# A change to a kernel

A Trainium2 kernel in Tile. Each change is traced through the code before it is run; then its result is given, and at the end why.

## The inputs

The reference program's inputs, by name, type and shape:

~~~text
L0_attn_a_x: float32 [4, 512, 128]
L0_attn_a_W: float32 [400, 128]
L0_attn_b_Wi: float32 [128, 128]
L0_attn_b_Wf: float32 [128, 128]
L0_attn_b_Wg: float32 [128, 128]
L0_attn_b_conv_i: float32 [128, 4]
L0_attn_b_conv_f: float32 [128, 4]
L0_attn_b_g_norm_weight: float32 [128]
L0_attn_b_Wo: float32 [128, 128]
L0_ffn_gate_w: float32 [8, 128]
L0_ffn_expert_bias: float32 [8]
L0_ffn_w1: float32 [8, 128, 352]
L0_ffn_w2: float32 [8, 352, 128]
L0_ffn_w3: float32 [8, 128, 352]
~~~

## The kernel

This version passes the check below.

~~~python
from contextlib import ExitStack
import concourse.bass as bass
import concourse.tile as tile
from concourse import mybir
from concourse.masks import make_identity
from concourse._compat import with_exitstack
FP = mybir.dt.float32
BF = mybir.dt.bfloat16
I32 = mybir.dt.int32
AF = mybir.ActivationFunctionType
ALU = mybir.AluOpType
AX = mybir.AxisListType
PSUM = bass.MemoryType.PSUM
P = 128
LN_EPS = 1e-5
ATT_EPS = 1e-7
RMS_EPS = 1e-5
NEG = -30000.0
LOW = -3.0e38
@with_exitstack
def kernel_body(
    ctx: ExitStack,
    tc: tile.TileContext,
    x: bass.AP,
    W: bass.AP,
    Wi: bass.AP,
    Wf: bass.AP,
    Wg: bass.AP,
    conv_i: bass.AP,
    conv_f: bass.AP,
    g_norm: bass.AP,
    Wo: bass.AP,
    gate_w: bass.AP,
    expert_bias: bass.AP,
    w1: bass.AP,
    w2: bass.AP,
    w3: bass.AP,
    out: bass.AP,
):
    nc = tc.nc
    B, T, C = x.shape
    NB = T // P
    NH = W.shape[0] - 3 * C
    HS = C // NH
    HV = HS + 1
    NG = NH // 4
    NE, _, HID = w1.shape
    CK = conv_i.shape[1]
    FCH = [(f, min(P, HID - f)) for f in range(0, HID, P)]
    assert T == 4 * P and C == P and HS == 8
    const = ctx.enter_context(tc.tile_pool(name="const", bufs=1))
    resid = ctx.enter_context(tc.tile_pool(name="resid", bufs=2 * B))
    lnp = ctx.enter_context(tc.tile_pool(name="ln", bufs=2))
    xs = []
    for b in range(B):
        xb = resid.tile([P, NB, C], FP, tag="x", name=f"x0_{b}")
        nc.sync.dma_start(out=xb, in_=x[b].rearrange("(n p) c -> p n c", p=P))
        xs.append(xb)
    wnat = const.tile([P, 2 * NG + 2, C], FP, tag="wnat", name="wnat")
    nc.vector.memset(wnat, 0.0)
    for qk in range(2):
        rows = W[qk * C : (qk + 1) * C, :].rearrange("(g j d) c -> j d g c", j=4, d=HS)
        for j in range(4):
            nc.scalar.dma_start(
                out=wnat[32 * j : 32 * j + HS, qk * NG : (qk + 1) * NG, :], in_=rows[j]
            )
    nc.scalar.dma_start(out=wnat[:, 2 * NG, :], in_=W[2 * C : 3 * C, :])
    nc.scalar.dma_start(out=wnat[:NH, 2 * NG + 1, :], in_=W[3 * C : 3 * C + NH, :])
    gnat = const.tile([NE, C], FP, tag="gnat", name="gnat")
    nc.scalar.dma_start(out=gnat, in_=gate_w)
    bias8 = const.tile([P, NE], FP, tag="bias8", name="bias8")
    nc.scalar.dma_start(out=bias8, in_=expert_bias.partition_broadcast(P))
    w1s = const.tile([P, NE, HID], FP, tag="w1s", name="w1s")
    w3s = const.tile([P, NE, HID], FP, tag="w3s", name="w3s")
    w2s = const.tile([P, NE, len(FCH), C], FP, tag="w2s", name="w2s")
    nc.sync.dma_start(out=w1s, in_=w1.rearrange("e c f -> c e f"))
    nc.sync.dma_start(out=w3s, in_=w3.rearrange("e c f -> c e f"))
    for k, (f0, fn) in enumerate(FCH):
        nc.sync.dma_start(
            out=w2s[:fn, :, k, :], in_=w2[:, f0 : f0 + fn, :].rearrange("e f c -> f e c")
        )
    hw = const.tile([P, 4, C], FP, tag="hw", name="hw")
    for k, w in enumerate((Wi, Wf, Wg, Wo)):
        nc.sync.dma_start(out=hw[:, k, :], in_=w)
    cw = const.tile([P, 2, CK], FP, tag="cw", name="cw")
    nc.sync.dma_start(out=cw[:, 0, :], in_=conv_i)
    nc.sync.dma_start(out=cw[:, 1, :], in_=conv_f)
    gn = const.tile([P, 1], FP, tag="gn", name="gn")
    nc.sync.dma_start(out=gn, in_=g_norm.unsqueeze(1))
    ident = const.tile([P, P], FP, tag="ident", name="ident")
    make_identity(nc, ident)
    ones = const.tile([P, P], FP, tag="ones", name="ones")
    nc.gpsimd.memset(ones, 1.0)
    upto = const.tile([P, P], FP, tag="upto", name="upto")
    nc.gpsimd.affine_select(
        out=upto, in_=ones, pattern=[[1, P]], compare_op=ALU.is_ge, fill=0.0,
        base=0, channel_multiplier=-1,
    )
    after = const.tile([P, P], FP, tag="after", name="after")
    nc.gpsimd.affine_select(
        out=after, in_=ones, pattern=[[-1, P]], compare_op=ALU.is_gt, fill=0.0,
        base=0, channel_multiplier=1,
    )
    negm = const.tile([P, P], FP, tag="negm", name="negm")
    nc.vector.tensor_scalar(negm, upto, -NEG, NEG, ALU.mult, ALU.add)
    negm4 = const.tile([P, 4, P], BF, tag="negm4", name="negm4")
    nc.vector.tensor_copy(negm4, negm.unsqueeze(1).to_broadcast([P, 4, P]))
    identb = const.tile([P, P], BF, tag="identb", name="identb")
    nc.vector.tensor_copy(identb, ident)
    eps = const.tile([P, 1], FP, tag="eps", name="eps")
    nc.vector.memset(eps, LN_EPS)
    reps = const.tile([P, 1], FP, tag="reps", name="reps")
    nc.vector.memset(reps, RMS_EPS)
    aeps = const.tile([P, 1], FP, tag="aeps", name="aeps")
    nc.vector.memset(aeps, ATT_EPS)
    eidx = const.tile([P, NE], FP, tag="eidx", name="eidx")
    for e in range(NE):
        nc.gpsimd.memset(eidx[:, e : e + 1], float(e - NE))
    def center(xb, ss, nm):
        sm = lnp.tile([P, NB], FP, tag="ln_sm", name=f"sm_{nm}")
        nc.vector.tensor_reduce(sm, xb, AX.X, ALU.add)
        nc.vector.tensor_scalar_mul(sm, sm, 1.0 / C)
        xc = lnp.tile([P, NB, C], FP, tag="ln_xc", name=f"xc_{nm}", bufs=B)
        nc.vector.tensor_tensor(
            xc, xb, sm.unsqueeze(2).to_broadcast([P, NB, C]), ALU.subtract
        )
        sq = lnp.tile([P, NB, C], FP, tag="ln_sq", name=f"sq_{nm}")
        nc.scalar.activation(sq, xc, AF.Square)
        nc.vector.tensor_reduce(ss, sq, AX.X, ALU.add)
        return xc
    def inv_std(ss, n, nm):
        nc.scalar.activation(ss, ss, AF.Sqrt, bias=eps, scale=1.0 / C)
        nc.vector.reciprocal(ss, ss)
    def scaled(xc, rs, nm):
        xn = lnp.tile([P, NB, C], FP, tag="ln_xn", name=f"xn_{nm}")
        nc.vector.tensor_tensor(
            xn, xc, rs.unsqueeze(2).to_broadcast([P, NB, C]), ALU.mult
        )
        return xn
    def transposed(pool, tag, dst, xn, nm):
        ps = pool.tile([P, NB, C], FP, tag=tag, name=f"ps_{nm}")
        for n in range(NB):
            nc.tensor.transpose(ps[:, n, :], xn[:, n, :], ident)
        nc.scalar.copy(dst, ps.rearrange("p n c -> p (n c)"))
    def attention():
        ctx_a = ExitStack()
        ap1 = ctx_a.enter_context(tc.tile_pool(name="a1", bufs=1))
        ap2 = ctx_a.enter_context(tc.tile_pool(name="a2", bufs=2))
        ap3 = ctx_a.enter_context(tc.tile_pool(name="a3", bufs=3))
        ps_m = ctx_a.enter_context(tc.tile_pool(name="pa_m", bufs=2, space=PSUM))
        ps_s = ctx_a.enter_context(tc.tile_pool(name="pa_s", bufs=2, space=PSUM))
        ps_o = ctx_a.enter_context(tc.tile_pool(name="pa_o", bufs=1, space=PSUM))
        wT = ap1.tile([P, 2 * NG + 2, P], FP, tag="wT", name="wT")
        for k0 in range(0, 2 * NG + 2, 4):
            kn = min(4, 2 * NG + 2 - k0)
            pw = ps_m.tile([P, 4, P], FP, tag="m", name=f"pw_{k0}")
            for k in range(kn):
                nc.tensor.transpose(pw[:, k, :], wnat[:, k0 + k, :], ident)
            nc.vector.tensor_copy(wT[:, k0 : k0 + kn, :], pw[:, :kn, :])
        od = ps_o.tile([P, T], FP, tag="od", name="od")
        oo = ps_o.tile([P, (NB - 1) * P], FP, tag="oo", name="oo")
        nc.vector.memset(od, 0.0)
        nc.vector.memset(oo, 0.0)
        ss = ap1.tile([P, B, NB], FP, tag="ss", name="ss_a")
        xcs = [center(xs[b], ss[:, b, :], f"a{b}") for b in range(B)]
        inv_std(ss, B * NB, "a")
        xnT = []
        pr = ps_m.tile([P, B * NB, NH], FP, tag="m", name="pr")
        for b in range(B):
            xn = scaled(xcs[b], ss[:, b, :], f"a{b}")
            t = ap1.tile([P, T], FP, tag=f"xnT{b}", name=f"xnT_{b}")
            transposed(ps_s, "s", t, xn, f"a{b}")
            xnT.append(t)
            for n in range(NB):
                nc.tensor.matmul(
                    pr[:, b * NB + n, :], t[:, n * P : (n + 1) * P],
                    wT[:, 2 * NG + 1, :NH], start=True, stop=True,
                )
        lg = ap1.tile([P, B * NB, NH], FP, tag="lg", name="lg")
        rneg = ap1.tile([P, B * NB, NH], FP, tag="rneg", name="rneg")
        nc.vector.tensor_scalar(lg, pr, 0.0, None, ALU.min)
        nc.vector.scalar_tensor_tensor(rneg, lg, 2.0, pr, ALU.mult, ALU.subtract)
        nc.scalar.activation(rneg, rneg, AF.Exp)
        nc.scalar.activation(rneg, rneg, AF.Ln, bias=ones[:, 0:1])
        nc.vector.tensor_tensor(lg, lg, rneg, ALU.subtract)
        pairs = [(i, j) for i in range(1, NB) for j in range(i)]
        def per_batch(b):
            v = ap2.tile([P, NB, NH, HV], FP, tag="v", name=f"v_{b}")
            o = ap2.tile([P, len(pairs), NH, HV], FP, tag="vo", name=f"vo_{b}")
            nc.gpsimd.memset(v[:, :, :, HS:HV], 1.0)
            pv = ps_m.tile([P, NB, C], FP, tag="m", name=f"pv_{b}")
            for n in range(NB):
                nc.tensor.matmul(
                    pv[:, n, :], xnT[b][:, n * P : (n + 1) * P], wT[:, 2 * NG, :],
                    start=True, stop=True,
                )
            nc.scalar.copy(
                v.rearrange("p n h w -> p (n h) w")[:, :, 0:HS],
                pv.rearrange("p n (h d) -> p (n h) d", d=HS),
            )
            pe = ps_m.tile([P, NB - 1 + len(pairs), NH], FP, tag="m", name=f"pe_{b}")
            for i in range(1, NB):
                nc.tensor.matmul(
                    pe[:, i - 1, :], upto, lg[:, b * NB + i, :], start=True, stop=True
                )
            for k, (i, j) in enumerate(pairs):
                for m in range(j, i):
                    nc.tensor.matmul(
                        pe[:, NB - 1 + k, :], after if m == j else ones,
                        lg[:, b * NB + m, :], start=(m == j), stop=(m == i - 1),
                    )
            ab = ap2.tile([P, NB - 1 + len(pairs), NH], FP, tag="ab", name=f"ab_{b}")
            nc.scalar.activation(ab, pe, AF.Exp)
            for k, (i, j) in enumerate(pairs):
                nc.gpsimd.tensor_tensor(
                    o[:, k, :, :], v[:, j, :, :],
                    ab[:, NB - 1 + k, :].unsqueeze(2).to_broadcast([P, NH, HV]), ALU.mult,
                )
            yb = ap2.tile([P, NB, NH, HV], FP, tag="yb", name=f"yb_{b}")
            return v, o, ab, yb
        def absolute(dst, src):
            nc.vector.tensor_scalar(
                dst.bitcast(I32), src.bitcast(I32), 0x7FFFFFFF, None, ALU.bitwise_and
            )
        SLOT = (0, 0, 2, 1)
        def front(b, g):
            qk = []
            for w in range(2):
                pq = ps_m.tile([P, T], FP, tag="m", name=f"pq_{b}_{g}_{w}")
                nc.tensor.matmul(pq, wT[:, w * NG + g, :], xnT[b], start=True, stop=True)
                t = ap3.tile([P, T], FP, tag=f"qk{w}", name=f"qk_{b}_{g}_{w}")
                if w == 0:
                    nc.scalar.copy(t, pq)
                else:
                    nc.vector.tensor_copy(t, pq)
                qk.append(t)
            qT, kT = qk
            ea = ap2.tile([P, 4, P], FP, tag="ea", name=f"ea_{b}_{g}")
            eb = ap2.tile([P, 4, NB - 1, P], FP, tag="eb", name=f"eb_{b}_{g}")
            for i in range(NB):
                lm = ap3.tile([P, 4, P], FP, tag="lm", name=f"lm_{b}_{g}_{i}")
                nc.gpsimd.tensor_tensor(
                    lm, upto.unsqueeze(1).to_broadcast([P, 4, P]),
                    lg[:, b * NB + i, 4 * g : 4 * g + 4].unsqueeze(2).to_broadcast([P, 4, P]),
                    ALU.mult,
                )
                pd = ps_m.tile([P, 4, P], FP, tag="m", name=f"pd_{b}_{g}_{i}")
                nc.tensor.matmul(pd, after, lm, start=True, stop=False)
                nc.tensor.matmul(pd, identb, negm4, start=False, stop=True)
                nc.scalar.activation(ea if i == 0 else eb[:, :, SLOT[i], :], pd, AF.Exp)
            pas, pbs = [], []
            for pp in range(2):
                sa = ps_s.tile([P, 2, T], FP, tag="s", name=f"sa_{b}_{g}_{pp}")
                for u in range(2):
                    r = slice(32 * (2 * pp + u), 32 * (2 * pp + u) + HS)
                    nc.tensor.matmul(sa[:, u, :], kT[r, 0:P], qT[r, :], start=True, stop=True)
                pa = ap2.tile([P, 2, T], FP, tag=f"pa{pp}", name=f"pa_{b}_{g}_{pp}")
                absolute(pa, sa)
                nc.scalar.activation(pa, pa, AF.Square, bias=aeps)
                nc.gpsimd.tensor_tensor(
                    pa[:, :, 0:P], pa[:, :, 0:P], ea[:, 2 * pp : 2 * pp + 2, :], ALU.mult
                )
                pas.append(pa)
                for u in range(2):
                    hh = 2 * pp + u
                    r = slice(32 * hh, 32 * hh + HS)
                    sb = ps_s.tile([P, 2, T], FP, tag="s", name=f"sb_{b}_{g}_{hh}")
                    for bank, c0, s, t0, t1 in (
                        (0, 0, 1, 2, 4), (0, 256, 1, 1, 2), (1, 0, 3, 3, 4), (1, 128, 2, 2, 4),
                    ):
                        nc.tensor.matmul(
                            sb[:, bank, c0 : c0 + (t1 - t0) * P], kT[r, s * P : (s + 1) * P],
                            qT[r, t0 * P : t1 * P], start=True, stop=True,
                        )
                    pb = ap2.tile([P, 2, 384], FP, tag=f"pb{hh}", name=f"pb_{b}_{g}_{hh}")
                    absolute(pb, sb[:, :, 0:384])
                    nc.scalar.activation(pb, pb, AF.Square, bias=aeps)
                    diag = pb.rearrange("p a c -> p (a c)")[:, 256:640]
                    nc.gpsimd.tensor_tensor(
                        diag, diag, eb[:, hh, :, :].rearrange("p i t -> p (i t)"), ALU.mult
                    )
                    pbs.append(pb.rearrange("p a c -> p (a c)"))
            return pas, pbs
        PCOL = {(1, 1): 256, (2, 1): 0, (3, 1): 128, (2, 2): 512, (3, 2): 640, (3, 3): 384}
        def back(b, g, v, o, ab, yb, pas, pbs):
            for hh in range(4):
                h = 4 * g + hh
                rows = slice(32 * hh, 32 * hh + HV)
                def p_of(i, j):
                    if j == 0:
                        return pas[hh // 2][:, hh % 2, i * P : (i + 1) * P]
                    return pbs[hh][:, PCOL[i, j] : PCOL[i, j] + P]
                for i in range(NB):
                    cols = slice(i * P, (i + 1) * P)
                    nc.tensor.matmul(
                        od[rows, cols], v[:, i, h, :], p_of(i, i), start=True, stop=True
                    )
                for i in range(1, NB):
                    cols = slice((i - 1) * P, i * P)
                    for j in range(i):
                        nc.tensor.matmul(
                            oo[rows, cols], o[:, pairs.index((i, j)), h, :], p_of(i, j),
                            start=(j == 0), stop=(j == i - 1),
                        )
            ods = ap2.tile([P, T], FP, tag="ods", name=f"ods_{b}_{g}")
            nc.scalar.copy(ods, od)
            oos = ap2.tile([P, (NB - 1) * P], FP, tag="oos", name=f"oos_{b}_{g}")
            nc.vector.tensor_copy(oos, oo)
            to = ps_m.tile([P, NB - 1, 4, 32], FP, tag="m", name=f"to_{b}_{g}")
            for i in range(NB - 1):
                nc.tensor.transpose(
                    to[:, i, :, :].rearrange("p h w -> p (h w)"),
                    oos[:, i * P : (i + 1) * P], ident,
                )
            yo = ap2.tile([P, NB - 1, 4, HV], FP, tag="yo", name=f"yo_{b}_{g}")
            nc.vector.tensor_tensor(
                yo, to[:, :, :, 0:HV],
                ab[:, 0 : NB - 1, 4 * g : 4 * g + 4].unsqueeze(3).to_broadcast(
                    [P, NB - 1, 4, HV]
                ),
                ALU.mult,
            )
            td = ps_m.tile([P, NB, 4, 32], FP, tag="m", name=f"td_{b}_{g}")
            for i in range(NB):
                nc.tensor.transpose(
                    td[:, i, :, :].rearrange("p h w -> p (h w)"),
                    ods[:, i * P : (i + 1) * P], ident,
                )
            hs = slice(4 * g, 4 * g + 4)
            nc.vector.tensor_copy(yb[:, 0, hs, :], td[:, 0, :, 0:HV])
            nc.vector.tensor_tensor(yb[:, 1:, hs, :], td[:, 1:, :, 0:HV], yo, ALU.add)
        def finish(b, yb):
            rc = ap2.tile([P, NB * NH], FP, tag="rc", name=f"rc_{b}")
            y = yb.rearrange("p n h w -> p (n h) w")
            nc.vector.reciprocal(rc, y[:, :, HS])
            ym = ap2.tile([P, NB * NH, HS], FP, tag="ym", name=f"ym_{b}")
            nc.vector.tensor_tensor(
                ym, y[:, :, 0:HS], rc.unsqueeze(2).to_broadcast([P, NB * NH, HS]), ALU.mult
            )
            xb = resid.tile([P, NB, C], FP, tag="x", name=f"x1_{b}")
            nc.vector.tensor_tensor(
                xb.rearrange("p n (h d) -> p (n h) d", d=HS),
                xs[b].rearrange("p n (h d) -> p (n h) d", d=HS), ym, ALU.add,
            )
            xs[b] = xb
        pending = None
        def flush():
            b, g, made, pa, pb = pending
            back(b, g, *made, pa, pb)
            if g == NG - 1:
                finish(b, made[-1])
        for b in range(B):
            made = per_batch(b)
            for g in range(NG):
                pa, pb = front(b, g)
                if pending is not None:
                    flush()
                pending = (b, g, made, pa, pb)
        flush()
        ctx_a.close()
    def ffn(gen, store):
        ctx_f = ExitStack()
        fp1 = ctx_f.enter_context(tc.tile_pool(name=f"f1_{gen}", bufs=1))
        fp2 = ctx_f.enter_context(tc.tile_pool(name=f"f2_{gen}", bufs=2))
        fp3 = ctx_f.enter_context(tc.tile_pool(name=f"f3_{gen}", bufs=3))
        ps_m = ctx_f.enter_context(tc.tile_pool(name=f"pf_m{gen}", bufs=2, space=PSUM))
        ps_a = ctx_f.enter_context(tc.tile_pool(name=f"pf_a{gen}", bufs=2, space=PSUM))
        ps_o = ctx_f.enter_context(tc.tile_pool(name=f"pf_o{gen}", bufs=2, space=PSUM))
        gT = fp1.tile([P, NE], FP, tag="gT", name=f"gT_{gen}")
        pg = ps_m.tile([P, NE], FP, tag="m", name=f"pg_{gen}")
        nc.tensor.transpose(pg, gnat, ident[:NE, :NE])
        nc.vector.tensor_copy(gT, pg)
        def prep(b):
            nm = f"{gen}_{b}"
            ss = fp2.tile([P, NB], FP, tag="ss", name=f"ss_{nm}")
            xc = center(xs[b], ss, nm)
            inv_std(ss, NB, nm)
            xn = scaled(xc, ss, nm)
            xnT = fp2.tile([P, T], FP, tag="xnT", name=f"xnT_{nm}")
            transposed(ps_m, "m", xnT, xn, nm)
            pl = ps_m.tile([P, NB, NE], FP, tag="m", name=f"pl_{nm}")
            for n in range(NB):
                nc.tensor.matmul(
                    pl[:, n, :], xnT[:, n * P : (n + 1) * P], gT, start=True, stop=True
                )
            def small(tag):
                return fp2.tile([P, NB, NE], FP, tag=tag, name=f"{tag}_{nm}")
            def col(tag):
                return fp2.tile([P, NB], FP, tag=tag, name=f"{tag}_{nm}")
            def wide(c):
                return c.unsqueeze(2).to_broadcast([P, NB, NE])
            sc, key, hot1, hot2, tmp = (small(t) for t in ("sc", "key", "hot1", "hot2", "tmp"))
            mx = col("mx")
            nc.vector.tensor_reduce(mx, pl, AX.X, ALU.max)
            nc.vector.tensor_tensor(sc, pl, wide(mx), ALU.subtract)
            nc.scalar.activation(sc, sc, AF.Exp)
            nc.vector.tensor_reduce(mx, sc, AX.X, ALU.add)
            nc.vector.reciprocal(mx, mx)
            nc.vector.tensor_tensor(sc, sc, wide(mx), ALU.mult)
            nc.vector.tensor_tensor(
                key, sc, bias8.unsqueeze(1).to_broadcast([P, NB, NE]), ALU.add
            )
            ids = eidx.unsqueeze(1).to_broadcast([P, NB, NE])
            best = col("best")
            for k, hot in enumerate((hot1, hot2)):
                if k:
                    nc.vector.scalar_tensor_tensor(key, hot1, LOW, key, ALU.mult, ALU.add)
                nc.vector.tensor_reduce(best, key, AX.X, ALU.max)
                nc.vector.tensor_tensor(tmp, key, wide(best), ALU.is_equal)
                nc.vector.tensor_tensor(tmp, tmp, ids, ALU.mult)
                nc.vector.tensor_reduce(best, tmp, AX.X, ALU.min)
                nc.vector.tensor_tensor(hot, wide(best), ids, ALU.is_equal)
            nc.vector.tensor_tensor(hot1, hot1, hot2, ALU.add)
            nc.vector.tensor_tensor(sc, sc, hot1, ALU.mult)
            xsT = fp2.tile([P, NE, T], FP, tag="xsT", name=f"xsT_{nm}")
            for n in range(NB):
                dg = fp2.tile([P, NE, P], FP, tag="dg", name=f"dg_{nm}_{n}")
                nc.gpsimd.tensor_tensor(
                    dg, ident.unsqueeze(1).to_broadcast([P, NE, P]),
                    sc[:, n, :].unsqueeze(2).to_broadcast([P, NE, P]), ALU.mult,
                )
                for q in range(0, NE, 4):
                    px = ps_m.tile([P, 4, P], FP, tag="m", name=f"px_{nm}_{n}_{q}")
                    nc.tensor.matmul(px, xn[:, n, :], dg[:, q : q + 4, :], start=True, stop=True)
                    nc.vector.tensor_copy(xsT[:, q : q + 4, n * P : (n + 1) * P], px)
            return xsT
        def experts(b, xsT):
            nm = f"{gen}_{b}"
            po = ps_o.tile([P, T], FP, tag="o", name=f"po_{nm}")
            last = NE * len(FCH) - 1
            waiting = []
            def second():
                u, e, k, fn, h = waiting.pop(0)
                nc.tensor.matmul(
                    po, w2s[:fn, e, k, :], h[:fn, :], start=(u == 0), stop=(u == last)
                )
            for e in range(NE):
                for k, (f0, fn) in enumerate(FCH):
                    u = e * len(FCH) + k
                    a1 = ps_a.tile([P, T], FP, tag="a1", name=f"a1_{nm}_{u}")
                    nc.tensor.matmul(
                        a1[:fn, :], w1s[:, e, f0 : f0 + fn], xsT[:, e, :], start=True, stop=True
                    )
                    a3 = ps_a.tile([P, T], FP, tag="a3", name=f"a3_{nm}_{u}")
                    nc.tensor.matmul(
                        a3[:fn, :], w3s[:, e, f0 : f0 + fn], xsT[:, e, :], start=True, stop=True
                    )
                    sl = fp3.tile([P, T], FP, tag="sl", name=f"sl_{nm}_{u}")
                    nc.scalar.activation(sl[:fn, :], a1[:fn, :], AF.Silu)
                    h = fp3.tile([P, T], FP, tag="h", name=f"h_{nm}_{u}")
                    nc.vector.tensor_tensor(h[:fn, :], sl[:fn, :], a3[:fn, :], ALU.mult)
                    waiting.append((u, e, k, fn, h))
                    if len(waiting) > 1:
                        second()
            second()
            ot = fp2.tile([P, T], FP, tag="ot", name=f"ot_{nm}")
            nc.scalar.copy(ot, po)
            pt = ps_m.tile([P, NB, C], FP, tag="m", name=f"pt_{nm}")
            for n in range(NB):
                nc.tensor.transpose(pt[:, n, :], ot[:, n * P : (n + 1) * P], ident)
            xb = resid.tile([P, NB, C], FP, tag="x", name=f"xf_{nm}")
            nc.vector.tensor_tensor(xb, xs[b], pt, ALU.add)
            xs[b] = xb
            if store:
                nc.sync.dma_start(out=out[b].rearrange("(n p) c -> p n c", p=P), in_=xb)
        ready = [prep(0)]
        for b in range(B):
            if b + 1 < B:
                ready.append(prep(b + 1))
            experts(b, ready[b])
        ctx_f.close()
    def hgrn():
        ctx_h = ExitStack()
        hp1 = ctx_h.enter_context(tc.tile_pool(name="h1", bufs=1))
        hp2 = ctx_h.enter_context(tc.tile_pool(name="h2", bufs=2))
        hpB = ctx_h.enter_context(tc.tile_pool(name="hB", bufs=B))
        ps_t = ctx_h.enter_context(tc.tile_pool(name="ph_t", bufs=2, space=PSUM))
        ps_p = ctx_h.enter_context(tc.tile_pool(name="ph_p", bufs=3, space=PSUM))
        ps_y = ctx_h.enter_context(tc.tile_pool(name="ph_y", bufs=1, space=PSUM))
        ss = hp1.tile([P, B, NB], FP, tag="ss", name="ss_h")
        xcs = [center(xs[b], ss[:, b, :], f"h{b}") for b in range(B)]
        inv_std(ss, B * NB, "h")
        pss = ps_y.tile([P, B, NB], FP, tag="pss", name="pss")
        gated = []
        for b in range(B):
            xn = scaled(xcs[b], ss[:, b, :], f"h{b}")
            xnT = hp2.tile([P, T], FP, tag="xnT", name=f"xnT_h{b}")
            transposed(ps_t, "t", xnT, xn, f"h{b}")
            acc = []
            for w in range(2):
                pp = ps_p.tile([P, T], FP, tag="p", name=f"pp_{b}_{w}")
                nc.tensor.matmul(pp, hw[:, w, :], xnT, start=True, stop=True)
                raw = hp2.tile([P, CK - 1 + T], FP, tag=f"raw{w}", name=f"raw_{b}_{w}")
                nc.gpsimd.memset(raw[:, 0 : CK - 1], 0.0)
                nc.scalar.copy(raw[:, CK - 1 :], pp)
                a = hp2.tile([P, T], FP, tag=f"acc{w}", name=f"acc_{b}_{w}")
                nc.vector.tensor_scalar(a, raw[:, 0:T], cw[:, w, 0:1], None, ALU.mult)
                for k in range(1, CK):
                    nc.vector.scalar_tensor_tensor(
                        a, raw[:, k : k + T], cw[:, w, k : k + 1], a, ALU.mult, ALU.add
                    )
                acc.append(a)
            pg = ps_p.tile([P, T], FP, tag="p", name=f"pg_{b}")
            nc.tensor.matmul(pg, hw[:, 2, :], xnT, start=True, stop=True)
            def full(tag):
                return hp2.tile([P, T], FP, tag=tag, name=f"{tag}_{b}")
            fg, si, sg, om, o, o2 = (full(t) for t in ("fg", "si", "sg", "om", "o", "o2"))
            nc.scalar.activation(fg, acc[1], AF.Sigmoid)
            nc.scalar.activation(si, acc[0], AF.Sigmoid)
            nc.scalar.activation(sg, pg, AF.Sigmoid)
            nc.gpsimd.tensor_scalar(om, fg, -1.0, 1.0, ALU.mult, ALU.add)
            nc.gpsimd.tensor_tensor(si, si, acc[0], ALU.mult)
            nc.gpsimd.tensor_tensor(si, si, om, ALU.mult)
            nc.vector.tensor_tensor_scan(o, fg, si, 0.0, ALU.mult, ALU.add)
            nc.scalar.activation(o2, o, AF.Square)
            for n in range(NB):
                nc.tensor.matmul(
                    pss[:, b, n : n + 1], o2[:, n * P : (n + 1) * P], ones[:, 0:1],
                    start=True, stop=True,
                )
            nc.vector.tensor_tensor(sg, sg, pg, ALU.mult)
            og = hpB.tile([P, T], FP, tag="og", name=f"og_{b}")
            nc.vector.scalar_tensor_tensor(og, o, gn, sg, ALU.mult, ALU.mult)
            gated.append(og)
        rr = hp1.tile([P, B, NB], FP, tag="rr", name="rr")
        nc.scalar.activation(rr, pss, AF.Sqrt, bias=reps, scale=1.0 / C)
        nc.vector.reciprocal(rr, rr)
        for b in range(B):
            py = ps_t.tile([P, NB, C], FP, tag="t", name=f"py_{b}")
            for n in range(NB):
                nc.tensor.matmul(
                    py[:, n, :], gated[b][:, n * P : (n + 1) * P], hw[:, 3, :],
                    start=True, stop=True,
                )
            ym = hp2.tile([P, NB, C], FP, tag="ym", name=f"ymh_{b}")
            nc.vector.tensor_tensor(
                ym, py, rr[:, b, :].unsqueeze(2).to_broadcast([P, NB, C]), ALU.mult
            )
            xb = resid.tile([P, NB, C], FP, tag="x", name=f"xh_{b}")
            nc.vector.tensor_tensor(xb, xs[b], ym, ALU.add)
            xs[b] = xb
        ctx_h.close()
    attention()
    ffn(1, False)
    hgrn()
    ffn(2, True)
_INS = [
    "L0_attn_a_x", "L0_attn_a_W", "L0_attn_b_Wi", "L0_attn_b_Wf", "L0_attn_b_Wg",
    "L0_attn_b_conv_i", "L0_attn_b_conv_f", "L0_attn_b_g_norm_weight", "L0_attn_b_Wo",
    "L0_ffn_gate_w", "L0_ffn_expert_bias", "L0_ffn_w1", "L0_ffn_w2", "L0_ffn_w3",
]
_OUTS = [((4, 512, 128), "float32")]
def kernel(**inputs):
    import numpy as _np
    import concourse.bacc as _bacc
    import concourse.tile as _tile
    from concourse import mybir as _mybir
    from concourse.bass_utils import run_bass_kernel_spmd as _run
    nc = _bacc.Bacc("TRN2", target_bir_lowering=False, num_devices=1)
    arrays, args = {}, []
    for name in _INS:
        a = _np.ascontiguousarray(inputs[name])
        arrays[f"in_{name}_dram"] = a
        args.append(nc.dram_tensor(f"in_{name}_dram", a.shape, _mybir.dt.from_np(a.dtype), kind="ExternalInput").ap())
    for i, (shape, dtype) in enumerate(_OUTS):
        dt = _mybir.dt.from_np(_np.dtype(dtype))
        args.append(nc.dram_tensor(f"out_{i}_dram", shape, dt, kind="ExternalOutput").ap())
    with _tile.TileContext(nc) as tc:
        kernel_body(tc, *args)
    r = _run(nc, [arrays], core_ids=[0])
    got = tuple(r.results[0][f"out_{i}_dram"] for i in range(len(_OUTS)))
    return got[0]
~~~

## The check

Each version is built for the chip and then run in the instruction-level simulator with its race detector on. The run must end, and the outputs must be finite and agree with the reference within bounds. A version can fail by a data race, a semaphore race, a deadlock, NaN or inf, wrong values, a read of memory that it has not written, or a refusal by the build. The simulator fills memory that was never written with NaN and refuses most reads of bytes that still belong to an earlier tile. Tile gives a tile its slot at its first write; tiles of one tag take their slots in the order in which the code first writes them, while other ready work may be reordered; a deadlock over slots is found when the kernel is built.

## Change 1, to the kernel above

~~~diff
--- before.py
+++ after.py
@@ -56,16 +56,11 @@
         xb = resid.tile([P, NB, C], FP, tag="x", name=f"x0_{b}")
         nc.sync.dma_start(out=xb, in_=x[b].rearrange("(n p) c -> p n c", p=P))
         xs.append(xb)
-    wnat = const.tile([P, 2 * NG + 2, C], FP, tag="wnat", name="wnat")
-    nc.vector.memset(wnat, 0.0)
-    for qk in range(2):
-        rows = W[qk * C : (qk + 1) * C, :].rearrange("(g j d) c -> j d g c", j=4, d=HS)
-        for j in range(4):
-            nc.scalar.dma_start(
-                out=wnat[32 * j : 32 * j + HS, qk * NG : (qk + 1) * NG, :], in_=rows[j]
-            )
-    nc.scalar.dma_start(out=wnat[:, 2 * NG, :], in_=W[2 * C : 3 * C, :])
-    nc.scalar.dma_start(out=wnat[:NH, 2 * NG + 1, :], in_=W[3 * C : 3 * C + NH, :])
+    wnat = const.tile([P, 4, C], FP, tag="wnat", name="wnat")
+    nc.scalar.dma_start(
+        out=wnat[:, 0:3, :], in_=W[0 : 3 * C, :].rearrange("(k p) c -> p k c", p=P)
+    )
+    nc.scalar.dma_start(out=wnat[:NH, 3, :], in_=W[3 * C : 3 * C + NH, :])
     gnat = const.tile([NE, C], FP, tag="gnat", name="gnat")
     nc.scalar.dma_start(out=gnat, in_=gate_w)
     bias8 = const.tile([P, NE], FP, tag="bias8", name="bias8")
@@ -150,13 +145,17 @@
         ps_m = ctx_a.enter_context(tc.tile_pool(name="pa_m", bufs=2, space=PSUM))
         ps_s = ctx_a.enter_context(tc.tile_pool(name="pa_s", bufs=2, space=PSUM))
         ps_o = ctx_a.enter_context(tc.tile_pool(name="pa_o", bufs=1, space=PSUM))
-        wT = ap1.tile([P, 2 * NG + 2, P], FP, tag="wT", name="wT")
-        for k0 in range(0, 2 * NG + 2, 4):
-            kn = min(4, 2 * NG + 2 - k0)
-            pw = ps_m.tile([P, 4, P], FP, tag="m", name=f"pw_{k0}")
-            for k in range(kn):
-                nc.tensor.transpose(pw[:, k, :], wnat[:, k0 + k, :], ident)
-            nc.vector.tensor_copy(wT[:, k0 : k0 + kn, :], pw[:, :kn, :])
+        wT = ap1.tile([P, 4, P], FP, tag="wT", name="wT")
+        pw = ps_m.tile([P, 4, P], FP, tag="m", name="pw")
+        for k in range(3):
+            nc.tensor.transpose(pw[:, k, :], wnat[:, k, :], ident)
+        nc.tensor.transpose(pw[:, 3, :NH], wnat[:NH, 3, :], ident[:NH, :NH])
+        nc.vector.tensor_copy(wT[:, 0:3, :], pw[:, 0:3, :])
+        nc.vector.tensor_copy(wT[:, 3, :NH], pw[:, 3, :NH])
+        hsel = ap1.tile([P, NG], FP, tag="hsel", name="hsel")
+        nc.vector.tensor_reduce(
+            hsel, ident.rearrange("p (j g d) -> p g j d", g=NG, d=HS), AX.XY, ALU.add
+        )
         od = ps_o.tile([P, T], FP, tag="od", name="od")
         oo = ps_o.tile([P, (NB - 1) * P], FP, tag="oo", name="oo")
         nc.vector.memset(od, 0.0)
@@ -174,7 +173,7 @@
             for n in range(NB):
                 nc.tensor.matmul(
                     pr[:, b * NB + n, :], t[:, n * P : (n + 1) * P],
-                    wT[:, 2 * NG + 1, :NH], start=True, stop=True,
+                    wT[:, 3, :NH], start=True, stop=True,
                 )
         lg = ap1.tile([P, B * NB, NH], FP, tag="lg", name="lg")
         rneg = ap1.tile([P, B * NB, NH], FP, tag="rneg", name="rneg")
@@ -185,13 +184,22 @@
         nc.vector.tensor_tensor(lg, lg, rneg, ALU.subtract)
         pairs = [(i, j) for i in range(1, NB) for j in range(i)]
         def per_batch(b):
+            pq = ps_m.tile([P, T], FP, tag="m", name=f"pq_{b}")
+            nc.tensor.matmul(pq, wT[:, 0, :], xnT[b], start=True, stop=True)
+            qT = ap2.tile([P, T], FP, tag="qT", name=f"qT_{b}")
+            nc.scalar.copy(qT, pq)
+            pk = ps_m.tile([P, T], FP, tag="m", name=f"pk_{b}")
+            nc.tensor.matmul(pk, wT[:, 1, :], xnT[b], start=True, stop=True)
+            kT = ap2.tile([P, NG, T], FP, tag="kT", name=f"kT_{b}")
+            for g in range(NG):
+                nc.vector.tensor_scalar(kT[:, g, :], pk, hsel[:, g : g + 1], None, ALU.mult)
             v = ap2.tile([P, NB, NH, HV], FP, tag="v", name=f"v_{b}")
             o = ap2.tile([P, len(pairs), NH, HV], FP, tag="vo", name=f"vo_{b}")
             nc.gpsimd.memset(v[:, :, :, HS:HV], 1.0)
             pv = ps_m.tile([P, NB, C], FP, tag="m", name=f"pv_{b}")
             for n in range(NB):
                 nc.tensor.matmul(
-                    pv[:, n, :], xnT[b][:, n * P : (n + 1) * P], wT[:, 2 * NG, :],
+                    pv[:, n, :], xnT[b][:, n * P : (n + 1) * P], wT[:, 2, :],
                     start=True, stop=True,
                 )
             nc.scalar.copy(
@@ -217,118 +225,105 @@
                     ab[:, NB - 1 + k, :].unsqueeze(2).to_broadcast([P, NH, HV]), ALU.mult,
                 )
             yb = ap2.tile([P, NB, NH, HV], FP, tag="yb", name=f"yb_{b}")
-            return v, o, ab, yb
+            return qT, kT, v, o, ab, yb
         def absolute(dst, src):
             nc.vector.tensor_scalar(
                 dst.bitcast(I32), src.bitcast(I32), 0x7FFFFFFF, None, ALU.bitwise_and
             )
-        SLOT = (0, 0, 2, 1)
-        def front(b, g):
-            qk = []
-            for w in range(2):
-                pq = ps_m.tile([P, T], FP, tag="m", name=f"pq_{b}_{g}_{w}")
-                nc.tensor.matmul(pq, wT[:, w * NG + g, :], xnT[b], start=True, stop=True)
-                t = ap3.tile([P, T], FP, tag=f"qk{w}", name=f"qk_{b}_{g}_{w}")
-                if w == 0:
-                    nc.scalar.copy(t, pq)
+        ROUND = (
+            ((0, 0, 4),),
+            ((1, 1, 3), (3, 3, 1)),
+            ((2, 2, 2),),
+        )
+        AT = {(t, 0): (0, t * P) for t in range(NB)}
+        AT.update({(1, 1): (1, 0), (2, 1): (1, P), (3, 1): (1, 2 * P), (3, 3): (1, 3 * P)})
+        AT.update({(2, 2): (2, 0), (3, 2): (2, P)})
+        def decay(b, g, i, dec):
+            lm = ap3.tile([P, 4, P], FP, tag="lm", name=f"lm_{b}_{g}_{i}")
+            nc.gpsimd.tensor_tensor(
+                lm, upto.unsqueeze(1).to_broadcast([P, 4, P]),
+                lg[:, b * NB + i, g::NG].unsqueeze(2).to_broadcast([P, 4, P]), ALU.mult,
+            )
+            pd = ps_m.tile([P, 4, P], FP, tag="m", name=f"pd_{b}_{g}_{i}")
+            nc.tensor.matmul(pd, after, lm, start=True, stop=False)
+            nc.tensor.matmul(pd, identb, negm4, start=False, stop=True)
+            nc.scalar.activation(dec[:, i, :, :], pd, AF.Exp)
+        def scores(b, g, qT, kT, rnd, pair, dec):
+            heads = range(4) if rnd == 2 else range(2 * pair, 2 * pair + 2)
+            n = 2 if rnd == 2 else 4
+            sp = ps_s.tile([P, 2, T], FP, tag="s", name=f"s_{b}_{g}_{rnd}_{pair}")
+            for s, t0, tn in ROUND[rnd]:
+                c0 = AT[t0, s][1]
+                for hh in heads:
+                    r = slice(32 * hh, 32 * hh + 32)
+                    c = c0 + (hh // 2) * 2 * P if rnd == 2 else c0
+                    nc.tensor.matmul(
+                        sp[:, hh % 2, c : c + tn * P], kT[r, g, s * P : (s + 1) * P],
+                        qT[r, t0 * P : (t0 + tn) * P], start=True, stop=True,
+                    )
+            pa = ap2.tile([P, 2, T], FP, tag=f"p{rnd}{pair}", name=f"p_{b}_{g}_{rnd}_{pair}")
+            absolute(pa, sp)
+            nc.scalar.activation(pa, pa, AF.Square, bias=aeps)
+            for i, j in ((0, 0), (1, 1), (3, 3), (2, 2)):
+                at, c = AT[i, j]
+                if at != rnd:
+                    continue
+                if rnd == 2:
+                    d = pa.rearrange("p u (w n c) -> p w u n c", w=2, c=P)[:, :, :, 0, :]
+                    e = dec[:, i, :, :].rearrange("p (w u) c -> p w u c", w=2)
+                    for w in range(2):
+                        nc.gpsimd.tensor_tensor(d[:, w], d[:, w], e[:, w], ALU.mult)
                 else:
-                    nc.vector.tensor_copy(t, pq)
-                qk.append(t)
-            qT, kT = qk
-            ea = ap2.tile([P, 4, P], FP, tag="ea", name=f"ea_{b}_{g}")
-            eb = ap2.tile([P, 4, NB - 1, P], FP, tag="eb", name=f"eb_{b}_{g}")
-            for i in range(NB):
-                lm = ap3.tile([P, 4, P], FP, tag="lm", name=f"lm_{b}_{g}_{i}")
-                nc.gpsimd.tensor_tensor(
-                    lm, upto.unsqueeze(1).to_broadcast([P, 4, P]),
-                    lg[:, b * NB + i, 4 * g : 4 * g + 4].unsqueeze(2).to_broadcast([P, 4, P]),
-                    ALU.mult,
-                )
-                pd = ps_m.tile([P, 4, P], FP, tag="m", name=f"pd_{b}_{g}_{i}")
-                nc.tensor.matmul(pd, after, lm, start=True, stop=False)
-                nc.tensor.matmul(pd, identb, negm4, start=False, stop=True)
-                nc.scalar.activation(ea if i == 0 else eb[:, :, SLOT[i], :], pd, AF.Exp)
-            pas, pbs = [], []
-            for pp in range(2):
-                sa = ps_s.tile([P, 2, T], FP, tag="s", name=f"sa_{b}_{g}_{pp}")
-                for u in range(2):
-                    r = slice(32 * (2 * pp + u), 32 * (2 * pp + u) + HS)
-                    nc.tensor.matmul(sa[:, u, :], kT[r, 0:P], qT[r, :], start=True, stop=True)
-                pa = ap2.tile([P, 2, T], FP, tag=f"pa{pp}", name=f"pa_{b}_{g}_{pp}")
-                absolute(pa, sa)
-                nc.scalar.activation(pa, pa, AF.Square, bias=aeps)
-                nc.gpsimd.tensor_tensor(
-                    pa[:, :, 0:P], pa[:, :, 0:P], ea[:, 2 * pp : 2 * pp + 2, :], ALU.mult
-                )
-                pas.append(pa)
-                for u in range(2):
-                    hh = 2 * pp + u
-                    r = slice(32 * hh, 32 * hh + HS)
-                    sb = ps_s.tile([P, 2, T], FP, tag="s", name=f"sb_{b}_{g}_{hh}")
-                    for bank, c0, s, t0, t1 in (
-                        (0, 0, 1, 2, 4), (0, 256, 1, 1, 2), (1, 0, 3, 3, 4), (1, 128, 2, 2, 4),
-                    ):
+                    d = pa[:, :, c : c + P]
+                    nc.gpsimd.tensor_tensor(
+                        d, d, dec[:, i, 2 * pair : 2 * pair + 2, :], ALU.mult
+                    )
+            return pa
+        def values(g, v, o, tiles, jobs):
+            for i, j in jobs:
+                rnd, c = AT[i, j]
+                for hh in range(4):
+                    h = NG * hh + g
+                    rows = slice(32 * hh, 32 * hh + HV)
+                    if rnd == 2:
+                        p = tiles[2, 0][:, hh % 2, c + (hh // 2) * 2 * P :][:, :P]
+                    else:
+                        p = tiles[rnd, hh // 2][:, hh % 2, c : c + P]
+                    if i == j:
                         nc.tensor.matmul(
-                            sb[:, bank, c0 : c0 + (t1 - t0) * P], kT[r, s * P : (s + 1) * P],
-                            qT[r, t0 * P : t1 * P], start=True, stop=True,
+                            od[rows, i * P : (i + 1) * P], v[:, i, h, :], p,
+                            start=True, stop=True,
                         )
-                    pb = ap2.tile([P, 2, 384], FP, tag=f"pb{hh}", name=f"pb_{b}_{g}_{hh}")
-                    absolute(pb, sb[:, :, 0:384])
-                    nc.scalar.activation(pb, pb, AF.Square, bias=aeps)
-                    diag = pb.rearrange("p a c -> p (a c)")[:, 256:640]
-                    nc.gpsimd.tensor_tensor(
-                        diag, diag, eb[:, hh, :, :].rearrange("p i t -> p (i t)"), ALU.mult
-                    )
-                    pbs.append(pb.rearrange("p a c -> p (a c)"))
-            return pas, pbs
-        PCOL = {(1, 1): 256, (2, 1): 0, (3, 1): 128, (2, 2): 512, (3, 2): 640, (3, 3): 384}
-        def back(b, g, v, o, ab, yb, pas, pbs):
-            for hh in range(4):
-                h = 4 * g + hh
-                rows = slice(32 * hh, 32 * hh + HV)
-                def p_of(i, j):
-                    if j == 0:
-                        return pas[hh // 2][:, hh % 2, i * P : (i + 1) * P]
-                    return pbs[hh][:, PCOL[i, j] : PCOL[i, j] + P]
-                for i in range(NB):
-                    cols = slice(i * P, (i + 1) * P)
-                    nc.tensor.matmul(
-                        od[rows, cols], v[:, i, h, :], p_of(i, i), start=True, stop=True
-                    )
-                for i in range(1, NB):
-                    cols = slice((i - 1) * P, i * P)
-                    for j in range(i):
+                    else:
                         nc.tensor.matmul(
-                            oo[rows, cols], o[:, pairs.index((i, j)), h, :], p_of(i, j),
+                            oo[rows, (i - 1) * P : i * P], o[:, pairs.index((i, j)), h, :], p,
                             start=(j == 0), stop=(j == i - 1),
                         )
+        def outputs(b, g, ab, yb):
+            oos = ap2.tile([P, (NB - 1) * P], FP, tag="oos", name=f"oos_{b}_{g}")
+            nc.vector.tensor_copy(oos, oo)
             ods = ap2.tile([P, T], FP, tag="ods", name=f"ods_{b}_{g}")
             nc.scalar.copy(ods, od)
-            oos = ap2.tile([P, (NB - 1) * P], FP, tag="oos", name=f"oos_{b}_{g}")
-            nc.vector.tensor_copy(oos, oo)
             to = ps_m.tile([P, NB - 1, 4, 32], FP, tag="m", name=f"to_{b}_{g}")
             for i in range(NB - 1):
                 nc.tensor.transpose(
                     to[:, i, :, :].rearrange("p h w -> p (h w)"),
                     oos[:, i * P : (i + 1) * P], ident,
                 )
-            yo = ap2.tile([P, NB - 1, 4, HV], FP, tag="yo", name=f"yo_{b}_{g}")
-            nc.vector.tensor_tensor(
-                yo, to[:, :, :, 0:HV],
-                ab[:, 0 : NB - 1, 4 * g : 4 * g + 4].unsqueeze(3).to_broadcast(
-                    [P, NB - 1, 4, HV]
-                ),
-                ALU.mult,
-            )
             td = ps_m.tile([P, NB, 4, 32], FP, tag="m", name=f"td_{b}_{g}")
             for i in range(NB):
                 nc.tensor.transpose(
                     td[:, i, :, :].rearrange("p h w -> p (h w)"),
                     ods[:, i * P : (i + 1) * P], ident,
                 )
-            hs = slice(4 * g, 4 * g + 4)
-            nc.vector.tensor_copy(yb[:, 0, hs, :], td[:, 0, :, 0:HV])
-            nc.vector.tensor_tensor(yb[:, 1:, hs, :], td[:, 1:, :, 0:HV], yo, ALU.add)
+            yo = ap2.tile([P, NB - 1, 4, HV], FP, tag="yo", name=f"yo_{b}_{g}")
+            nc.vector.tensor_tensor(
+                yo, to[:, :, :, 0:HV],
+                ab[:, 0 : NB - 1, g::NG].unsqueeze(3).to_broadcast([P, NB - 1, 4, HV]),
+                ALU.mult,
+            )
+            nc.vector.tensor_copy(yb[:, 0, g::NG, :], td[:, 0, :, 0:HV])
+            nc.vector.tensor_tensor(yb[:, 1:, g::NG, :], td[:, 1:, :, 0:HV], yo, ALU.add)
         def finish(b, yb):
             rc = ap2.tile([P, NB * NH], FP, tag="rc", name=f"rc_{b}")
             y = yb.rearrange("p n h w -> p (n h) w")
@@ -343,20 +338,47 @@
                 xs[b].rearrange("p n (h d) -> p (n h) d", d=HS), ym, ALU.add,
             )
             xs[b] = xb
-        pending = None
-        def flush():
-            b, g, made, pa, pb = pending
-            back(b, g, *made, pa, pb)
-            if g == NG - 1:
-                finish(b, made[-1])
-        for b in range(B):
-            made = per_batch(b)
-            for g in range(NG):
-                pa, pb = front(b, g)
-                if pending is not None:
-                    flush()
-                pending = (b, g, made, pa, pb)
-        flush()
+        steps = [(b, g) for b in range(B) for g in range(NG)]
+        made = per_batch(0)
+        prev = None
+        with tc.manual_schedule():
+            for n in range(len(steps) + 1):
+                cur = None
+                if n < len(steps):
+                    b, g = steps[n]
+                    if g == 0 and b:
+                        made = nxt
+                    cur = (b, g, made, {}, ap2.tile([P, NB, 4, P], FP, tag="dec", name=f"dec_{b}_{g}"))
+                def score(rnd, pair):
+                    if cur is not None:
+                        b, g, m, tiles, dec = cur
+                        tiles[rnd, pair] = scores(b, g, m[0], m[1], rnd, pair, dec)
+                def dcy(i):
+                    if cur is not None:
+                        decay(cur[0], cur[1], i, cur[4])
+                def vals(*jobs):
+                    if prev is not None:
+                        values(prev[1], prev[2][2], prev[2][3], prev[3], jobs)
+                dcy(0)
+                score(0, 0)
+                score(0, 1)
+                dcy(1)
+                vals((0, 0), (1, 0))
+                score(1, 0)
+                vals((2, 0), (2, 1), (1, 1))
+                score(1, 1)
+                dcy(3)
+                vals((3, 0), (3, 1), (3, 2))
+                score(2, 0)
+                dcy(2)
+                vals((3, 3), (2, 2))
+                if cur is not None and cur[1] == NG - 1 and cur[0] + 1 < B:
+                    nxt = per_batch(cur[0] + 1)
+                if prev is not None:
+                    outputs(prev[0], prev[1], prev[2][4], prev[2][5])
+                    if prev[1] == NG - 1:
+                        finish(prev[0], prev[2][5])
+                prev = cur
         ctx_a.close()
     def ffn(gen, store):
         ctx_f = ExitStack()
~~~

### Trace

1. Hunks in order.
- `wnat` shrinks to [P,4,C]; its memset goes; two DMAs fill `[:, 0:3, :]` and `[:NH, 3, :]`.
- `wT` becomes [P,4,P] from one `pw` (tag m); new `hsel` [P,NG].
- `pr` and `pv` read `wT[:, 3, :NH]` and `wT[:, 2, :]`.
- `per_batch` gains `pq`, `pk` (tag m), `qT`, `kT`.
- `front`/`back` become `decay`, `scores`, `values`, `outputs`; head index `h = NG * hh + g`; tags `p00`, `p01`, `p10`, `p11`, `p20`, `dec`.
- The driver becomes a 17-trip loop under `tc.manual_schedule()`.

2. Numbers. `HS == 8` and C=128 give NH=16, NG=4, HV=9, NB=4; B=4. A [P,2,T] fp32 tile is 4 KiB, two banks, one per index of the middle dimension.

3. Does the lost memset leave a read of unwritten `wnat`? The reads are `wnat[:, k, :]` for k<3, fully loaded, and `wnat[:NH, 3, :]`, loaded by the second DMA. The copy takes `pw[:, 3, :NH]` only and `pr` reads `wT[:, 3, :NH]` only. Every read byte has a writer.

4. Head selection. `ident.rearrange("p (j g d) -> p g j d")` splits column = 32j+8g+d, so `hsel[p, g]` is 1 when (p mod 32)//8 = g. Row p of `pk` is head p//8 = 4j+g'. `kT[r, g, ...]` with `r = slice(32*hh, 32*hh+32)` keeps only head 4hh+g, so the 32-row contraction is that head's score. This agrees with `h = NG * hh + g` and with `g::NG` on `lg`, `ab`, `yb` (g=1: heads 1, 5, 9, 13). The `tensor_scalar` has one PSUM tensor input and an SBUF pointer scalar, which is legal on VectorE.

5. Score layout. rnd 0: (s,t0,tn)=(0,0,4) fills columns 0:512. rnd 1: (1,1,3) fills 0:384 with t=1,2,3, and (3,3,1) fills 384:512. rnd 2: (2,2,2) at c=(hh//2)*256 fills both halves. `sp` is fully written before `absolute(pa, sp)`, and `AT` matches each block. Bank is `hh % 2`: in rnd 2, row tiles 0 and 2 both write bank 0, 1 and 3 bank 1. The Trainium skill, "PSUM — Partial Sum Buffer", states that two TensorE writes from different row tiles of one tiling mode into one bank and quadrant collide. hh=0 and hh=2 are separated only by the hh=1 matmul, with no wait printed: a possible bank conflict, in `score(2, 0)` of trip 0.

6. Who writes `dec[:, i]` before `scores` reads it? The loop `for i, j in ((0, 0), (1, 1), (3, 3), (2, 2))` reads `dec[:, i, ...]` whenever `at == rnd`. `AT[0,0]` has round 0, `AT[1,1]` and `AT[3,3]` round 1, `AT[2,2]` round 2. The only writer is `nc.scalar.activation(dec[:, i, :, :], pd, AF.Exp)` in `decay`. Trip n=0, new tile `dec_0_0`:
- `dcy(0)` writes `dec[:, 0]`; `score(0, 0)` and `score(0, 1)` read `dec[:, 0, 0:2]` and `[:, 0, 2:4]`. Written.
- `dcy(1)` writes `dec[:, 1]`.
- `score(1, 0)` reads `dec[:, 1, 0:2]`, written, then for (3,3), c=384, reads `dec[:, 3, 0:2, :]`.
- `score(1, 1)` reads `dec[:, 3, 2:4, :]`.
- `dcy(3)` stands after both. `dcy(2)` likewise stands after `score(2, 0)`, which reads `dec[:, 2]`.

The dependency follows the code order, so the activation of `dcy(3)` is a later write over those reads, not their producer. `dec_0_0` holds its slot from `dcy(0)`, and bytes 6144..8191 per partition of it have no writer under that name when GpSimd multiplies `pa[:, :, 384:512]`. The same occurs on a middle trip (n=7, slot last used by `dec_1_1`) and the last scoring trip (n=15). Had that range of SBUF never been touched, it holds NaN; otherwise it belongs to an earlier tile. Either way it is a read of memory this tile has not written, on every schedule.

7. Accumulation groups in `oo` (1536 bytes, one bank). Per quadrant hh: (1,0) start and stop, columns 0:128; (2,0) start, (2,1) stop, columns 128:256; (3,0) start, (3,1), (3,2) stop, columns 256:384. The Trainium skill, "PSUM — Partial Sum Buffer", has a start flag clear bits only over its bank and the quadrants written; the four hh write `rows` starting at 0, 32, 64, 96, so they stay independent. (1,1) goes to `od`, another bank. No group is cut by a foreign start. All four diagonal blocks of `od` are written before `outputs`.

8. PSUM and SBUF space. PSUM: m 2×1, s 2×2, `od` 1, `oo` 1 = 8 banks, unchanged. SBUF per partition, added: `qT` 4 KiB, `kT` 16, `dec` 16, five p tags 40 = 76 KiB. Removed: qk 12, `ea` 4, `eb` 12, pa 16, pb 24, `wT` and `wnat` 3 each = 74 KiB. Growth is about 2 KiB.

9. Slots under a fixed order. p tags have two slots: trip n writes `p00` of step n while `vals` reads step n−1; step n−2 was fully read in trip n−1. `per_batch(b+1)` at g=3 of batch b needs the slots of batch b−1: `v`, `vo`, `ab` were last read on trip (b,0); `yb`, first written only later in `outputs`, was last read by `finish` on that trip. Tag m: `pd` four times, `pq`, `pk`, `pv`, `pe`, then `to`, `td`; each is consumed before two more are written, with `to` read by `yo` while `td` holds the second slot. `pr` is released by the `lg` operations before the loop. No slot cycle forms. The lines defining `tc.manual_schedule()` are not printed.

10. Operands. `lg[:, b*NB+i, g::NG]` is a strided SBUF read on GpSimd; `d[:, w]` and `e[:, w]` are both [P,2,128] in SBUF. `n` in `scores` is a local and unused. `nxt` is assigned at g=3 before its use at the next g=0.

11. Weighing. The read of `dec[:, 3, 0:2, :]` in `score(1, 0)` of trip 0 is certain and precedes, in code order, the possible row-tile bank conflict of step 5 and the similar read of `dec[:, 2]`. The forecast is a failure by a read of unwritten or foreign bytes; a report as NaN, or a race report on the shared bank, are the lesser alternatives.

Verdict before the run: it reads memory that it has not written, or goes out of bounds (chance of passing: 2 in 100).

### Result

The version read memory that it had not written, or went out of bounds.

~~~text
RuntimeError: Attempt to read data for sbuf tensor dec_0_0_301 (id: 61) accessed memory that's uninitialized
~~~

## Why change 1 failed

Another version passed the same check. Against the failing version (the hunks that bear on the fault; one other is left out):

~~~diff
--- before.py
+++ after.py
@@ -249,31 +249,22 @@
             nc.tensor.matmul(pd, identb, negm4, start=False, stop=True)
             nc.scalar.activation(dec[:, i, :, :], pd, AF.Exp)
         def scores(b, g, qT, kT, rnd, pair, dec):
-            heads = range(4) if rnd == 2 else range(2 * pair, 2 * pair + 2)
-            n = 2 if rnd == 2 else 4
             sp = ps_s.tile([P, 2, T], FP, tag="s", name=f"s_{b}_{g}_{rnd}_{pair}")
+            n = 0
             for s, t0, tn in ROUND[rnd]:
-                c0 = AT[t0, s][1]
-                for hh in heads:
-                    r = slice(32 * hh, 32 * hh + 32)
-                    c = c0 + (hh // 2) * 2 * P if rnd == 2 else c0
+                for u in range(2):
+                    r = slice(32 * (2 * pair + u), 32 * (2 * pair + u) + 32)
                     nc.tensor.matmul(
-                        sp[:, hh % 2, c : c + tn * P], kT[r, g, s * P : (s + 1) * P],
+                        sp[:, u, n : n + tn * P], kT[r, g, s * P : (s + 1) * P],
                         qT[r, t0 * P : (t0 + tn) * P], start=True, stop=True,
                     )
-            pa = ap2.tile([P, 2, T], FP, tag=f"p{rnd}{pair}", name=f"p_{b}_{g}_{rnd}_{pair}")
-            absolute(pa, sp)
+                n += tn * P
+            pa = ap2.tile([P, 2, n], FP, tag=f"p{rnd}{pair}", name=f"p_{b}_{g}_{rnd}_{pair}")
+            absolute(pa, sp[:, :, 0:n])
             nc.scalar.activation(pa, pa, AF.Square, bias=aeps)
-            for i, j in ((0, 0), (1, 1), (3, 3), (2, 2)):
-                at, c = AT[i, j]
-                if at != rnd:
-                    continue
-                if rnd == 2:
-                    d = pa.rearrange("p u (w n c) -> p w u n c", w=2, c=P)[:, :, :, 0, :]
-                    e = dec[:, i, :, :].rearrange("p (w u) c -> p w u c", w=2)
-                    for w in range(2):
-                        nc.gpsimd.tensor_tensor(d[:, w], d[:, w], e[:, w], ALU.mult)
-                else:
+            for i in range(NB):
+                at, c = AT[i, i]
+                if at == rnd:
                     d = pa[:, :, c : c + P]
                     nc.gpsimd.tensor_tensor(
                         d, d, dec[:, i, 2 * pair : 2 * pair + 2, :], ALU.mult
@@ -364,14 +352,15 @@
                 score(0, 1)
                 dcy(1)
                 vals((0, 0), (1, 0))
+                dcy(3)
                 score(1, 0)
                 vals((2, 0), (2, 1), (1, 1))
                 score(1, 1)
-                dcy(3)
                 vals((3, 0), (3, 1), (3, 2))
+                dcy(2)
                 score(2, 0)
-                dcy(2)
                 vals((3, 3), (2, 2))
+                score(2, 1)
                 if cur is not None and cur[1] == NG - 1 and cur[0] + 1 < B:
                     nxt = per_batch(cur[0] + 1)
                 if prev is not None:
~~~

The message names a `dec_0_0` tile, the one made on trip 0. Its only writer is `nc.scalar.activation(dec[:, i, :, :], pd, AF.Exp)` in `decay`. The driver calls `dcy(0)`, `score(0, 0)`, `score(0, 1)`, `dcy(1)`, then `score(1, 0)`. `AT[3,3]` has round 1, so `score(1, 0)` multiplies `pa[:, :, 384:512]` by `dec[:, 3, 0:2, :]`, while `dcy(3)` stands after `score(1, 1)`. Dependencies follow the order of the code: a read depends only on writes traced before it, so nothing has written block 3. The message names the tile, not the instruction. Blocks 0 and 1 are written before they are read, so the refused read is of block 3 or block 2, and this read of block 3 is the first of them in code order. `score(2, 0)` before `dcy(2)` has the same fault on block 2.

The repair moves `dcy(3)` above `score(1, 0)` and `dcy(2)` above `score(2, 0)`. Each block then has its writer ahead of its reader, which is a cure. The original kernel was protected because `front` wrote `ea` and all of `eb` in one loop before any score was multiplied.

A chip would be harmed too: diagonal blocks 2 and 3 would be multiplied by stale SBUF bytes instead of their decay and causal mask (not run).

The trace in hindsight. The forecast was right. Step 6 decided it: "`dcy(3)` stands after both", with block 3 at bytes 6144..8191 of `dec_0_0`. Step 9 rested on the unprinted `tc.manual_schedule()`; the message shows that the build accepted it and found no slot cycle. Step 6 left open whether the bytes were untouched or another tile's; the message says uninitialized. The second fault, step 5's shared bank for row tiles 0 and 2 in round 2, was not reported, and the result does not settle it. The passing version no longer has it within one `sp` tile: `scores` writes `sp[:, u, ...]`, one row tile per bank, and adds `score(2, 1)`.

To carry over. When producer and consumer helpers are split and interleaved by hand in a driver loop, list for each consumer call every slice it reads, following lookup tables such as `AT`, and check that the call writing that slice of the same tile stands earlier in the code.
